# Buffering of the expert activation's linear term between the Scalar, Vector and Pool engines

A Trainium2 kernel in raw Bass, reviewed for correctness before it was run.

## The reference

~~~python
import numpy as np
import jax
import jax.numpy as jnp
def _softmax(x, axis=-1):
    return jax.nn.softmax(x, axis=axis)
def _gelu(x):
    return jax.nn.gelu(x, approximate=True)
def _silu(x):
    return jax.nn.silu(x)
def _sigmoid(x):
    return jax.nn.sigmoid(x)
def _layernorm(x, axis=-1, eps=1e-05):
    m = jnp.mean(x, axis=axis, keepdims=True)
    v = jnp.var(x, axis=axis, keepdims=True)
    return (x - m) / jnp.sqrt(v + eps)
def _scatter_add(tgt, idx, src, axis=0):
    return tgt.at[idx].add(src)
def _segment_sum(src, seg, n):
    return jax.ops.segment_sum(src, seg, n)
kernel_name = 'mk_prb_d1_jaxref_r8_3ff0d7'
def setup_inputs(seed: int=0):
    np.random.seed(seed)
    _w = jnp.asarray
    def _L0_attn_setup():
        import jax, jax.numpy as jnp
        import numpy as np
        D_MODEL = 128
        N_HEADS = 16
        N_GROUPS = 4
        D_HEAD = D_MODEL // N_HEADS
        HPG = N_HEADS // N_GROUPS
        B, T = (2, 256)
        def _rope(x):
            t, d = (x.shape[2], x.shape[3])
            pos = jnp.arange(t, dtype=jnp.float32)[:, None]
            freq = jnp.exp(-(jnp.arange(0, d, 2, dtype=jnp.float32) / d) * jnp.log(jnp.float32(10000.0)))
            angle = pos * freq
            cos, sin = (jnp.cos(angle), jnp.sin(angle))
            xe, xo = (x[..., ::2], x[..., 1::2])
            re = xe * cos - xo * sin
            ro = xe * sin + xo * cos
            return jnp.stack([re, ro], axis=-1).reshape(x.shape)
        key = jax.random.key(seed)
        ks = jax.random.split(key, 10)
        s = 0.02
        return {'x': jax.random.normal(ks[0], (B, T, D_MODEL), dtype=jnp.float32), 'Wq': jax.random.normal(ks[1], (D_MODEL, D_MODEL), dtype=jnp.float32) * s, 'bq': jax.random.normal(ks[2], (D_MODEL,), dtype=jnp.float32) * s, 'Wk': jax.random.normal(ks[3], (D_MODEL, N_GROUPS * D_HEAD), dtype=jnp.float32) * s, 'bk': jax.random.normal(ks[4], (N_GROUPS * D_HEAD,), dtype=jnp.float32) * s, 'Wv': jax.random.normal(ks[5], (D_MODEL, N_GROUPS * D_HEAD), dtype=jnp.float32) * s, 'bv': jax.random.normal(ks[6], (N_GROUPS * D_HEAD,), dtype=jnp.float32) * s, 'Wo': jax.random.normal(ks[7], (D_MODEL, D_MODEL), dtype=jnp.float32) * s, 'bo': jax.random.normal(ks[8], (D_MODEL,), dtype=jnp.float32) * s}
    _L0_attn_in = _L0_attn_setup()
    def _L0_ffn_setup():
        import jax, jax.numpy as jnp
        import numpy as np
        B, S, H, DFF, E, K = (2, 256, 128, 256, 8, 2)
        def _moe(x, Wg, W1, b1, W2, b2, W3, b3):
            Bm, Sm, Hm = x.shape
            xt = x.reshape(-1, Hm)
            gout = xt @ Wg.T
            topv, topi = jax.lax.top_k(gout, K)
            w = jax.nn.softmax(topv, axis=-1)
            comb = jnp.einsum('tke,tk->te', jax.nn.one_hot(topi, E, dtype=x.dtype), w)
            g = jnp.einsum('th,efh->etf', xt, W1) + b1[:, None, :]
            v = jnp.einsum('th,efh->etf', xt, W2) + b2[:, None, :]
            h = jax.nn.silu(g) * v
            eo = jnp.einsum('etf,ehf->eth', h, W3) + b3[:, None, :]
            out = jnp.einsum('eth,te->th', eo, comb)
            return out.reshape(Bm, Sm, Hm)
        key = jax.random.key(seed)
        ks = jax.random.split(key, 8)
        sc_h = 1.0 / np.sqrt(H)
        sc_f = 1.0 / np.sqrt(DFF)
        x = jax.random.normal(ks[0], (B, S, H), dtype=jnp.float32)
        Wg = jax.random.uniform(ks[1], (E, H), jnp.float32, -sc_h, sc_h)
        W1 = jax.random.uniform(ks[2], (E, DFF, H), jnp.float32, -sc_h, sc_h)
        b1 = jax.random.uniform(ks[3], (E, DFF), jnp.float32, -sc_h, sc_h)
        W2 = jax.random.uniform(ks[4], (E, DFF, H), jnp.float32, -sc_h, sc_h)
        b2 = jax.random.uniform(ks[5], (E, DFF), jnp.float32, -sc_h, sc_h)
        W3 = jax.random.uniform(ks[6], (E, H, DFF), jnp.float32, -sc_f, sc_f)
        b3 = jax.random.uniform(ks[7], (E, H), jnp.float32, -sc_f, sc_f)
        return {'x': x, 'Wg': Wg, 'W1': W1, 'b1': b1, 'W2': W2, 'b2': b2, 'W3': W3, 'b3': b3}
    _L0_ffn_in = _L0_ffn_setup()
    _d = {'L0_attn_x': _L0_attn_in['x'], 'L0_attn_Wq': _L0_attn_in['Wq'], 'L0_attn_bq': _L0_attn_in['bq'], 'L0_attn_Wk': _L0_attn_in['Wk'], 'L0_attn_bk': _L0_attn_in['bk'], 'L0_attn_Wv': _L0_attn_in['Wv'], 'L0_attn_bv': _L0_attn_in['bv'], 'L0_attn_Wo': _L0_attn_in['Wo'], 'L0_attn_bo': _L0_attn_in['bo'], 'L0_ffn_Wg': _L0_ffn_in['Wg'], 'L0_ffn_W1': _L0_ffn_in['W1'], 'L0_ffn_b1': _L0_ffn_in['b1'], 'L0_ffn_W2': _L0_ffn_in['W2'], 'L0_ffn_b2': _L0_ffn_in['b2'], 'L0_ffn_W3': _L0_ffn_in['W3'], 'L0_ffn_b3': _L0_ffn_in['b3']}
    _x0 = _d['L0_attn_x']
    _d['L0_attn_x'] = jax.random.normal(jax.random.fold_in(jax.random.key(seed), 1), (2, 1024, 128), dtype=_x0.dtype)
    del _x0
    return _d
def reference(L0_attn_x, L0_attn_Wq, L0_attn_bq, L0_attn_Wk, L0_attn_bk, L0_attn_Wv, L0_attn_bv, L0_attn_Wo, L0_attn_bo, L0_ffn_Wg, L0_ffn_W1, L0_ffn_b1, L0_ffn_W2, L0_ffn_b2, L0_ffn_W3, L0_ffn_b3):
    def _L0_attn_ref(x, Wq, bq, Wk, bk, Wv, bv, Wo, bo):
        import jax, jax.numpy as jnp
        import numpy as np
        D_MODEL = 128
        N_HEADS = 16
        N_GROUPS = 4
        D_HEAD = D_MODEL // N_HEADS
        HPG = N_HEADS // N_GROUPS
        B, T = (2, 256)
        def _rope(x):
            t, d = (x.shape[2], x.shape[3])
            pos = jnp.arange(t, dtype=jnp.float32)[:, None]
            freq = jnp.exp(-(jnp.arange(0, d, 2, dtype=jnp.float32) / d) * jnp.log(jnp.float32(10000.0)))
            angle = pos * freq
            cos, sin = (jnp.cos(angle), jnp.sin(angle))
            xe, xo = (x[..., ::2], x[..., 1::2])
            re = xe * cos - xo * sin
            ro = xe * sin + xo * cos
            return jnp.stack([re, ro], axis=-1).reshape(x.shape)
        b, t, _ = x.shape
        q = (x @ Wq + bq).reshape(b, t, N_HEADS, D_HEAD).transpose(0, 2, 1, 3)
        k = (x @ Wk + bk).reshape(b, t, N_GROUPS, D_HEAD).transpose(0, 2, 1, 3)
        v = (x @ Wv + bv).reshape(b, t, N_GROUPS, D_HEAD).transpose(0, 2, 1, 3)
        k = jnp.repeat(k, HPG, axis=1)
        v = jnp.repeat(v, HPG, axis=1)
        q = _rope(q)
        k = _rope(k)
        scale = jnp.float32(np.sqrt(D_HEAD))
        scores = jnp.einsum('bhtd,bhsd->bhts', q, k) / scale
        causal = jnp.tril(jnp.ones((t, t), dtype=bool))
        scores = jnp.where(causal, scores, -jnp.inf)
        probs = jax.nn.softmax(scores, axis=-1)
        attn = jnp.einsum('bhts,bhsd->bhtd', probs, v)
        out = attn.transpose(0, 2, 1, 3).reshape(b, t, N_HEADS * D_HEAD)
        return out @ Wo + bo
    def _L0_ffn_ref(x, Wg, W1, b1, W2, b2, W3, b3):
        import jax, jax.numpy as jnp
        import numpy as np
        B, S, H, DFF, E, K = (2, 256, 128, 256, 8, 2)
        def _moe(x, Wg, W1, b1, W2, b2, W3, b3):
            Bm, Sm, Hm = x.shape
            xt = x.reshape(-1, Hm)
            gout = xt @ Wg.T
            topv, topi = jax.lax.top_k(gout, K)
            w = jax.nn.softmax(topv, axis=-1)
            comb = jnp.einsum('tke,tk->te', jax.nn.one_hot(topi, E, dtype=x.dtype), w)
            g = jnp.einsum('th,efh->etf', xt, W1) + b1[:, None, :]
            v = jnp.einsum('th,efh->etf', xt, W2) + b2[:, None, :]
            h = jax.nn.silu(g) * v
            eo = jnp.einsum('etf,ehf->eth', h, W3) + b3[:, None, :]
            out = jnp.einsum('eth,te->th', eo, comb)
            return out.reshape(Bm, Sm, Hm)
        return _moe(x, Wg, W1, b1, W2, b2, W3, b3)
    x = L0_attn_x
    xn = _layernorm(x, axis=-1)
    x = x + _L0_attn_ref(xn, L0_attn_Wq, L0_attn_bq, L0_attn_Wk, L0_attn_bk, L0_attn_Wv, L0_attn_bv, L0_attn_Wo, L0_attn_bo) + _L0_ffn_ref(xn, L0_ffn_Wg, L0_ffn_W1, L0_ffn_b1, L0_ffn_W2, L0_ffn_b2, L0_ffn_W3, L0_ffn_b3)
    return x
_drawn_inputs = setup_inputs
def setup_inputs(seed=0):
    import zlib
    import numpy as np
    out = dict(_drawn_inputs(seed))
    spreads = {}
    factors = {'L0_attn_Wq': 8.0,
     'L0_attn_bq': 8.0,
     'L0_attn_Wk': 8.0,
     'L0_attn_bk': 8.0,
     'L0_attn_Wv': 8.0,
     'L0_attn_bv': 8.0,
     'L0_attn_Wo': 8.0,
     'L0_attn_bo': 2.709,
     'L0_ffn_b1': 8.0,
     'L0_ffn_b2': 8.0,
     'L0_ffn_b3': 4.187}
    for name, (base, spread) in spreads.items():
        noise = np.random.default_rng([zlib.crc32(name.encode()), seed]).standard_normal(out[name].shape)
        drawn = base * np.exp(spread * noise) if base else spread * noise
        out[name] = jnp.asarray(drawn.astype(out[name].dtype))
    for name, factor in factors.items():
        out[name] = (out[name] * factor).astype(out[name].dtype)
    return out
~~~

## The kernel before

This version failed with a data race:

~~~text
RaceCondition: Single-core race (core 0)
WRITE(zz) without proper synchronization with prior op WRITE(zz) which is Activation instruction #24, but this WRITE is only synchronized with Activation instructions through #21.
Prior Instruction I-834 : ACT Activation out=[dt.float32@zz_set:[[512, 128], [1, 256]]] in=[dt.float32@bank6_set:[[512, 128], [1, 256]], dt.float32@half_b1_set:[[4, 128], [1, 1]], 0.5, 0] func=ActivationFunctionType.Identity  update:S[act_made]++1
Current Instruction I-840 : ACT Activation out=[dt.float32@zz_set:[[512, 128], [1, 256]]] in=[dt.float32@bank5_set:[[512, 128], [1, 256]], dt.float32@half_b1_set:[[4, 128], [1, 1]], 0.5, 0] func=ActivationFunctionType.Identity  update:S[act_made]++1
~~~

Parts that the change does not touch are left out, as marked.

~~~python
from contextlib import ExitStack
import concourse.bass as bass
from concourse import mybir
ALU = mybir.AluOpType
ACT = mybir.ActivationFunctionType
F32 = mybir.dt.float32
F32R = mybir.dt.float32r
BF16 = mybir.dt.bfloat16
AX_X = mybir.AxisListType.X
P = 128
B, T, D = 2, 1024, 128
HEADS, GROUPS, DH = 16, 4, 8
HPG = HEADS // GROUPS
E, DFF = 8, 256
TB = T // P
NTB = B * TB
NG = B * GROUPS
EPS = 1e-5
MASKED = -1e30
PARTS = 3
M_ROW = PARTS * PARTS * DH
PACK = {}
# ... lines 23 to 27 left out
PACK_N = _at
CONST = {}
# ... lines 30 to 34 left out
CONST_N = _at
CONST_FIRST = CONST["cosq"][0]
UNITS = 36
STEPS = 10
STEP_PARTS = [
# ... lines 40 to 50 left out
P_UNITS = []
STEP_LAST_UNIT = []
STEP_OF_UNIT = []
# ... lines 54 to 70 left out
HAS_DIAGONAL = [any(t0 == j * P for j, t0, n in parts) for parts in STEP_PARTS]
MASKS = sum(HAS_DIAGONAL)
S_UNITS = []
# ... lines 74 to 81 left out
RING_PER_GROUP = UNITS + 3
CHUNKS = 8
CHUNK = B * T // CHUNKS
POSITIONS = 40
PV_AT = {5: 0, 9: 1, 11: 2, 15: 3, 19: 4, 22: 5, 26: 6, 30: 7, 33: 8, 35: 9}
EVAC_AT = {12: 0, 36: 1}
OT_AT = {14: 0, 38: 1}
M_AT = 33
MOE_ITEMS = []
for _c in range(CHUNKS):
    MOE_ITEMS += [(_c, "up0"), (_c, "up1")] + ([(_c - 1, "down")] if _c else [])
MOE_ITEMS.append((CHUNKS - 1, "down"))
MOE_INDEX = {_item: _i for _i, _item in enumerate(MOE_ITEMS)}
def _spread(first, last, n):
    at = {}
    span = last - first + 1
    for i in range(n):
        at.setdefault(first + i * span // n, []).append(i)
    return at
S_AT = _spread(2, 31, UNITS)
P_AT = _spread(0, 33, UNITS)
MOE_AT = {}
for _i, _item in enumerate(MOE_ITEMS):
    MOE_AT.setdefault(min(_i * 33 // 21, 35) if _i < 23 else 38, []).append(_item)
H_LATER = 1
FIRST_MOE_AT = {_p: [MOE_ITEMS[_i] for _i in _which] for _p, _which in _spread(0, UNITS - 3, len(MOE_ITEMS)).items()}
FIRST_UP_LATER, FIRST_DOWN_LATER = 3, 2
Q1_MAKE_AT = (0, 8)
Q1_ROPE_AT = (3, 10)
Q1_PART_AT = (13, 17, 21)
def up_count(c, f):
    return 2 * c + f + 1
TAIL_AT = {0: [("comb", 0, 0)], 2: [("comb", 0, 1)], 4: [("comb", 0, 2)], 6: [("comb", 0, 3)], 8: [("turn", 0, 0)],
           10: [("turn", 0, 1)], 12: [("project", 0, 0)], 14: [("project", 0, 1)], 20: [("turn", 1, 0)],
           23: [("project", 1, 0)]}
TAIL_END = [("turn", 1, 1), ("project", 1, 1)]
TAIL_INDEX = {}
_i = 0
for _p in range(POSITIONS):
    for _w in TAIL_AT.get(_p, []) + ([("outputs", 1, OT_AT[_p])] if _p in OT_AT else []):
        TAIL_INDEX[_w] = _i
        _i += 1
for _w in TAIL_END:
    TAIL_INDEX[_w] = _i
    _i += 1
def attention_and_experts(nc, x, pack, const, wa, wd, zrow, out):
    q_dram = nc.dram_tensor("q_parts", (NG, PARTS, DH, HPG * T), BF16).ap()
    k_dram = nc.dram_tensor("k_parts", (NG, PARTS, DH, T), BF16).ap()
    with ExitStack() as ctx:
        def sb(name, shape, dt=F32):
            return ctx.enter_context(nc.sbuf_tensor(name, shape, dt))
        def sem(name):
            return ctx.enter_context(nc.semaphore(name))
        pk = sb("pk", [P, PACK_N])
        cn = sb("cn", [P, CONST_N])
        xs = sb("xs", [P, NTB, D])
        junk = xs[:, :, :].rearrange("p (n i) c -> p n (i c)", n=4)
        acc = sb("acc", [P, NTB, D])
        stats = sb("stats", [P, NTB, 6])
        meanvar = sb("meanvar", [P, NTB, 2])
        rstd = sb("rstd", [P, NTB])
        deviation = sb("deviation", [P, NTB])
        xT = sb("xT", [P, B * T])
        xh = sb("xh", [P, B * T], F32R)
        xl = sb("xl", [P, B * T], F32R)
        q_part = sb("q_part", [P, PARTS, T], BF16)
        krope_a = sb("krope_a", [P, 512])
        krope_b = sb("krope_b", [P, 512])
        k_part = sb("k_part", [P, PARTS, 512], BF16)
        qs = sb("qs", [P, 2, HPG * T], BF16)
        ks = sb("ks", [P, 2, T], BF16)
        vt = sb("vt", [P, NG, TB, 32])
        vcur = sb("vcur", [P, 2, TB, 32])
        pt = sb("pt", [P, 4, HPG * 512])
        rope_a, rope_b = pt[:, 3, 0:T], pt[:, 3, T:2 * T]
        mx = sb("mx", [P, HPG, TB])
        mx_a = sb("mx_a", [P, HPG, 4])
        mx_b = sb("mx_b", [P, HPG, 4])
        mrow = sb("mrow", [HPG * TB, PARTS, P], BF16)
        mres = sb("mres", [HPG * TB, 2, P])
        o_t = sb("o_t", [P, 2, 512])
        rl = sb("rl", [P, 2, 16])
        on = sb("on", [P, TB, NG // 2, 2 * HPG * DH])
        xn = sb("xn", [P, NTB, D])
        on_t = xn[:, :, :].rearrange("p (b i) c -> p b i c", b=B)
        gate = sb("gate", [P, NTB, E])
        gtmp = sb("gtmp", [P, 5, NTB, E])
        gcol = sb("gcol", [P, 6, NTB])
        comb = sb("comb", [P, E, NTB])
        comb_cur = sb("comb_cur", [P, 2, NTB])
        comb_t = sb("comb_t", [E, B * T])
        w_raw = sb("w_raw", [P, 2, 2 * DFF + 4])
        w_h = sb("w_h", [P, 2, 2 * DFF], F32R)
        w_l = sb("w_l", [P, 2, 2 * DFF], F32R)
        w_down = sb("w_down", [P, 2, 2 * D])
        half_b1 = sb("half_b1", [P, 2, 2])
        th = sb("th", [P, 2, 2, CHUNK])
        zz = sb("zz", [P, 2, CHUNK])
        h_part = sb("h_part", [P, 2, CHUNK])
        hh = sb("hh", [P, 2, 2, CHUNK])
        bank = [ctx.enter_context(nc.psum_tensor(f"bank{i}", [P, 512], F32)) for i in range(8)]
        p_bank = bank[0:2]
        r_bank = bank[2:5]
        o_bank = bank[5]
        m_bank = [bank[6], bank[7], bank[5]]
        def pkc(name, rows=P):
            a, b = PACK[name]
            return pk[0:rows, a:b]
        def cnc(name):
            a, b = CONST[name]
            return cn[:, a:b]
        ident = cnc("ident")
        x_loaded = [sem(f"x_loaded{b}") for b in range(B)]
        pack_loaded = sem("pack_loaded")
        const_loaded = sem("const_loaded")
        tables_loaded = sem("tables_loaded")
        var_due = sem("var_due")
        deviation_done = sem("deviation_done")
        xn_done = sem("xn_done")
        xT_made = sem("xT_made")
        xT_done = sem("xT_done")
        xh_done = sem("xh_done")
        xl_done = sem("xl_done")
        q_made = sem("q_made")
        q_taken = sem("q_taken")
        k_made = sem("k_made")
        k_taken = sem("k_taken")
        vg_made = sem("vg_made")
        part_due = sem("part_due")
        part_done = sem("part_done")
        q_stored = [sem(f"q_stored{b}") for b in range(B)]
        q_first = sem("q_first")
        k_stored = [sem(f"k_stored{b}") for b in range(B)]
        gate_due = sem("gate_due")
        gate_exp = sem("gate_exp")
        v_made = sem("v_made")
        comb_done = sem("comb_done")
        acc_begun = sem("acc_begun")
        cleared = sem("cleared")
        own = sem("own")
        stack_loaded = sem("stack_loaded")
        v_loaded = sem("v_loaded")
        w_loaded = [sem(f"w_loaded{par}") for par in range(2)]
        w_split = sem("w_split")
        comb_copied = sem("comb_copied")
        m_loaded = sem("m_loaded")
        minus_loaded = sem("minus_loaded")
        p_full = sem("p_full")
        exp_done = sem("exp_done")
        mask_done = sem("mask_done")
        pv_step = sem("pv_step")
        o_copied = sem("o_copied")
        r_full = sem("r_full")
        r_free = sem("r_free")
        mx_done = sem("mx_done")
        mrow_done = sem("mrow_done")
        up_made = sem("up_made")
        act_made = sem("act_made")
        factor_made = sem("factor_made")
        h_begun = sem("h_begun")
        h_made = sem("h_made")
        down_made = sem("down_made")
        acc_added = sem("acc_added")
        stored = sem("stored")
        P_CREDIT, R_CREDIT, PT_CREDIT, O_CREDIT, ACC_CREDIT = 2, 3, 4, 1, 2
        waited = sem("waited")
        STACK_DMAS = PARTS + 1 + 1
        PART_BASE = {"q0": 0, "k": 2 * PARTS, "q1": 3 * PARTS}
        block = ctx.enter_context(nc.Block())
        def wait_apart(eng, semaphore, value):
            eng.wait_ge(semaphore, value)
            eng.sem_inc(waited, 1)
        @block.sync
        def _(sp):
            def load_stack(m, par):
                for a in range(PARTS):
                    r = a * PARTS * DH
                    sp.dma_start(qs[r:r + PARTS * DH, par, :],
                                 q_dram[bass.ds(m, 1), a].to_broadcast([PARTS, DH, HPG * T])).then_inc(stack_loaded, 16)
                sp.dma_start(ks[0:M_ROW, par, :],
                             k_dram[bass.ds(m, 1)].rearrange("o a d t -> o (a d) t")
                             .to_broadcast([PARTS, PARTS * DH, T])).then_inc(stack_loaded, 16)
                sp.dma_start(qs[M_ROW:M_ROW + PARTS, par, :], zrow[0:PARTS, :]).then_inc(stack_loaded, 16)
            def load_v(m, par):
                sp.dma_start(vcur[:, par].rearrange("p j c -> p (j c)"),
                             vt[:, bass.ds(m, 1)].rearrange("p o j c -> p (o j c)")).then_inc(v_loaded, 16)
            def load_expert(m, par):
                sp.dma_start(w_raw[:, par, :], wa[bass.ds(m, 1)].rearrange("o p c -> (o p) c")).then_inc(w_loaded[par], 16)
                sp.dma_start(w_down[:, par, :], wd[bass.ds(m, 1)].rearrange("o p c -> (o p) c")).then_inc(w_loaded[par], 16)
            def load_maxima(m, par):
                sp.wait_ge(mrow_done, m + 1)
                for c in range(PARTS):
                    sp.dma_start(qs[M_ROW + c:M_ROW + c + 1, par, :], mrow[:, c, :]).then_inc(m_loaded, 16)
            def group(n, half, experts):
                sp.wait_ge(exp_done, n * UNITS + P_CREDIT)
# ... lines 277 to 320 left out
            load_maxima(0, 0)
            with sp.Fori(0, NG // 2 - 1) as k:
                for half in range(2):
                    group(2 * k + half, half, True)
            group(NG - 2, 0, False)
            for b in range(B):
                for i in range(2):
                    sp.wait_ge(r_free, NG * RING_PER_GROUP + TAIL_INDEX["project", b, i] + 1 + R_CREDIT)
                    sp.dma_start(out[b, 512 * i:512 * (i + 1)].rearrange("(i p) c -> p i c", p=P),
                                 acc[:, TB * b + 4 * i:TB * b + 4 * i + 4, :]).then_inc(stored, 16)
            sp.wait_ge(stored, 16 * B * 2)
        @block.gpsimd
        def _(pool):
            def split_expert(m, par, turn):
                wait_apart(pool, w_loaded[par], 32 * (turn + 1))
                pool.tensor_copy(w_h[:, par, :], w_raw[:, par, 0:2 * DFF]).then_inc(w_split, 1)
                pool.tensor_scalar(half_b1[:, par, :], w_raw[:, par, 2 * DFF:2 * DFF + 2], 0.5, None, ALU.mult)\
                    .then_inc(w_split, 1)
                pool.wait_ge(w_split, 3 * m + 1)
                pool.tensor_tensor(w_l[:, par, :], w_raw[:, par, 0:2 * DFF], w_h[:, par, :].bitcast(F32),
                                   ALU.subtract).then_inc(w_split, 1)
            def tokens_weights(m, par):
                pool.tensor_copy(comb_cur[:, par, :], comb[:, bass.ds(m, 1), :].rearrange("p o i -> p (o i)"))\
                    .then_inc(comb_copied, 1)
            def mask(n, half, s):
                wait_apart(pool, exp_done, n * UNITS + STEP_LAST_UNIT[s] + 1 + P_CREDIT)
                width = sum(w for _, _, w in STEP_PARTS[s])
                c = 0
                for _, _, w in STEP_PARTS[s]:
                    v = pt[:, (half * STEPS + s) % 4, 0:HPG * width].rearrange("p (h c) -> p h c", h=HPG)[:, :, c:c + P]
                    ins = pool.affine_select(out=v, in_=v, compare_op=ALU.is_ge, fill=0.0, base=0,
                                             pattern=[[0, HPG], [1, P]], channel_multiplier=-1)
                    c += w
                ins.then_inc(mask_done, 1)
            def expert_h(m, c, f):
                h = hh[:, c % 2, f, :]
                pool.wait_ge(factor_made, m * 2 * CHUNKS + up_count(c, f))
                pool.tensor_tensor(h_part[:, f, :], th[:, c % 2, f, :], h, ALU.mult).then_inc(h_begun, 1)
                pool.wait_ge(h_begun, m * 2 * CHUNKS + up_count(c, f))
                pool.tensor_tensor(h, h_part[:, f, :], h, ALU.add).then_inc(h_made, 1)
            def group(n, half, front, k=None):
                for pos in range(POSITIONS):
                    for s in range(STEPS):
                        if STEP_LAST_UNIT[s] in P_AT.get(pos, []) and HAS_DIAGONAL[s]:
                            mask(n, half, s)
                    if front:
                        for c, kind in MOE_AT.get(pos - H_LATER, []):
                            if kind != "down":
                                expert_h(n + 1, c, int(kind[2]))
                    if k is not None and pos == 12:
                        split_expert(n + 2, half, k + 1)
                        tokens_weights(n + 2, half)
                if front:
                    for pos in range(POSITIONS - H_LATER, POSITIONS):
                        assert all(kind == "down" for c, kind in MOE_AT.get(pos, []))
            pool.memset(qs[:, :, :].bitcast(F32), 0.0).then_inc(cleared, 1)
            pool.memset(ks[:, :, :].bitcast(F32), 0.0).then_inc(cleared, 1)
            pool.memset(vt[:, :, :, :], 0.0).then_inc(cleared, 1)
            pool.wait_ge(cleared, 3)
            pool.memset(vt[:, :, :, DH:DH + 1], 1.0).then_inc(cleared, 1)
            for b in range(B):
                pool.wait_ge(x_loaded[b], 16)
            pool.wait_ge(pack_loaded, 16)
            pool.tensor_tensor(acc[:, :, :], xs[:, :, :], pkc("bo").unsqueeze(1).to_broadcast([P, NTB, D]), ALU.add)\
                .then_inc(acc_begun, 1)
            for i in range(4):
                pool.wait_ge(xh_done, i + 1)
                pool.tensor_tensor(xl[:, 512 * i:512 * (i + 1)], xT[:, 512 * i:512 * (i + 1)],
                                   xh[:, 512 * i:512 * (i + 1)].bitcast(F32), ALU.subtract).then_inc(xl_done, 1)
            for e in range(2):
                split_expert(e, e, 0)
            pool.wait_ge(comb_done, 1)
            for e in range(2):
                tokens_weights(e, e)
            for c in range(CHUNKS):
                for f in range(2):
                    expert_h(0, c, f)
            with pool.Fori(0, NG // 2 - 1) as k:
                for half in range(2):
                    group(2 * k + half, half, True, k)
            group(NG - 2, 0, True)
            group(NG - 1, 1, False)
        @block.scalar
        def _(act):
            def exp_unit(n, half, u):
                s = STEP_OF_UNIT[u]
                first = STEP_LAST_UNIT[s - 1] + 1 if s else 0
                if u == first:
                    act.wait_ge(pv_step, n * STEPS + s + 1)
                act.wait_ge(p_full, n * UNITS + u + 1)
                at = (u - first) * 512
                nc.scalar.activation(pt[:, (half * STEPS + s) % 4, at:at + 512], p_bank[u % 2][:, :], ACT.Exp)\
                    .then_inc(exp_done, 1)
            def expert_act(m, par, c, f, banks=2):
                act.wait_ge(up_made, m * 2 * CHUNKS + 2 * c + f + 1)
                src = m_bank[MOE_INDEX[c, f"up{f}"] % banks][:, 0:CHUNK]
                nc.scalar.activation(th[:, c % 2, f, :], src, ACT.Tanh, bias=half_b1[:, par, f:f + 1], scale=0.5)
                nc.scalar.activation(zz[:, f, :], src, ACT.Identity, bias=half_b1[:, par, f:f + 1], scale=0.5)\
                    .then_inc(act_made, 1)
            def copy_outputs(n, x):
                act.wait_ge(pv_step, n * STEPS + (3, STEPS)[x] + PT_CREDIT)
                nc.scalar.copy(o_t[:, x, :], o_bank[:, :]).then_inc(o_copied, 1)
            def group(n, half, front):
                for pos in range(POSITIONS):
                    for u in P_AT.get(pos, []):
                        exp_unit(n, half, u)
                    if front:
                        for c, kind in MOE_AT.get(pos, []):
                            if kind != "down":
                                expert_act(n + 1, 1 - half, c, int(kind[2]))
                    if pos in EVAC_AT:
                        copy_outputs(n, EVAC_AT[pos])
            act.dma_start(cn[:, 0:CONST_FIRST], const[:, 0:CONST_FIRST]).then_inc(const_loaded, 16)
            act.dma_start(cn[:, CONST_FIRST:CONST_N], const[:, CONST_FIRST:CONST_N]).then_inc(tables_loaded, 16)
            act.sem_inc(exp_done, P_CREDIT)
            act.sem_inc(o_copied, O_CREDIT)
            for b in range(B):
                act.wait_ge(var_due, b + 1)
                nc.scalar.activation(deviation[:, TB * b:TB * (b + 1)], rstd[:, TB * b:TB * (b + 1)], ACT.Sqrt)\
                    .then_inc(deviation_done, 1)
            for i in range(4):
                act.wait_ge(xT_made, i + 1)
                nc.scalar.copy(xT[:, 512 * i:512 * (i + 1)], bank[i][:, :]).then_inc(xT_done, 1)
            for i in range(4):
                nc.scalar.copy(xh[:, 512 * i:512 * (i + 1)], bank[i][:, :]).then_inc(xh_done, 1)
            def round_q(b, a):
                for c in range(2):
                    act.wait_ge(part_due, PART_BASE[f"q{b}"] + 2 * a + c + 1)
                    half = slice(512 * c, 512 * (c + 1))
                    nc.scalar.copy(q_part[:, a, half], rope_a[:, half]).then_inc(part_done, 1)
            for a in range(PARTS):
                round_q(0, a)
            for a in range(PARTS):
                act.wait_ge(part_due, PART_BASE["k"] + a + 1)
                nc.scalar.copy(k_part[:, a, :], krope_a[:, :]).then_inc(part_done, 1)
            act.wait_ge(gate_due, 1)
            nc.scalar.activation(gcol[:, 3, :], gcol[:, 2, :], ACT.Exp).then_inc(gate_exp, 1)
            for u in range(UNITS):
                for c, kind in FIRST_MOE_AT.get(u, []):
                    if kind != "down":
                        expert_act(0, 0, c, int(kind[2]), 3)
                if u - 1 in Q1_PART_AT:
                    a = Q1_PART_AT.index(u - 1)
                    if a == 0:
                        act.wait_ge(q_first, 16 * PARTS)
                        act.wait_ge(q_stored[0], 16 * (GROUPS - 1) * PARTS)
                    round_q(1, a)
            with act.Fori(0, NG // 2 - 1) as k:
                for half in range(2):
                    group(2 * k + half, half, True)
            group(NG - 2, 0, True)
            group(NG - 1, 1, False)
        @block.vector
        def _(dve):
            steps = [0]
            def link(ins):
                ins.then_inc(own, 1)
                steps[0] += 1
                dve.wait_ge(own, steps[0])
            ring = {}
            def score_unit(m, u, r):
                wait_apart(dve, r_full, m_ring(m) + r + 1)
                b = r_bank[r % len(r_bank)]
                for h, i, s0, w, c in S_UNITS[u]:
                    src = b[:, c:c + w]
                    if i < 4:
                        dst = mx[:, h, i:i + 1]
                    else:
                        dst = (mx_b if s0 else mx_a)[:, h, i - 4:i - 3]
                    if s0 + w == (i + 1) * P:
                        ins = dve.tensor_tensor_reduce(junk[:, r % len(r_bank), c:c + w], src, cnc("mask")[:, 512 - w:512],
                                                       1.0, MASKED, ALU.add, ALU.max, dst)
                    else:
                        ins = dve.tensor_reduce(dst, src, AX_X, ALU.max)
                ins.then_inc(r_free, 1)
            def m_ring(m):
                return m * RING_PER_GROUP
            def group_maxima(m):
                dve.wait_ge(r_free, m_ring(m) + ring["last_score"] + 1 + R_CREDIT)
                dve.tensor_tensor(mx[:, :, 4:8], mx_a[:, :, :], mx_b[:, :, :], ALU.max).then_inc(mx_done, 1)
            def maxima_rows(m, r, taken=1):
                dve.wait_ge(r_full, m_ring(m) + r + 1)
                src = r_bank[r % len(r_bank)][0:HPG * TB, 0:P]
                base = 3 * m
                dve.tensor_copy(mrow[:, 0, :], src).then_inc(mstep, 1)
                dve.wait_ge(mstep, base + 1)
                dve.tensor_tensor(mres[:, 0, :], src, mrow[:, 0, :], ALU.subtract).then_inc(r_free, taken)
                dve.wait_ge(r_free, m_ring(m) + r + taken + R_CREDIT)
                dve.tensor_copy(mrow[:, 1, :], mres[:, 0, :]).then_inc(mstep, 1)
                dve.wait_ge(mstep, base + 2)
                dve.tensor_tensor(mres[:, 1, :], mres[:, 0, :], mrow[:, 1, :], ALU.subtract).then_inc(mstep, 1)
                dve.wait_ge(mstep, base + 3)
                dve.tensor_copy(mrow[:, 2, :], mres[:, 1, :]).then_inc(mrow_done, 1)
            mstep = sem("mstep")
            rlstep = sem("rlstep")
            def outputs(m, r, n, k, half, x):
                dve.wait_ge(r_full, m_ring(m) + r + 1)
                src = r_bank[r % len(r_bank)][:, :].rearrange("p (i h c) -> p i h c", i=4, h=HPG)
                flat = r_bank[r % len(r_bank)][:, :].rearrange("p (q c) -> p q c", c=32)
                dve.reciprocal(rl[:, x, :], flat[:, :, DH]).then_inc(rlstep, 1)
                dve.wait_ge(rlstep, 2 * n + x + 1)
                dst = on[:, 4 * x:4 * x + 4, bass.ds(k, 1), 32 * half:32 * half + 32]
                dst = dst.rearrange("p i o (h d) -> p (i o) h d", h=HPG)
                inv = rl[:, x, :].rearrange("p (i h) -> p i h", i=4).unsqueeze(3).to_broadcast([P, 4, HPG, DH])
                dve.tensor_tensor(dst, src[:, :, :, 0:DH], inv, ALU.mult).then_inc(r_free, 1)
            def expert_factor(m, par, c, f, banks):
                dve.wait_ge(act_made, m * 2 * CHUNKS + up_count(c, f))
                dve.scalar_tensor_tensor(out=hh[:, c % 2, f, :],
                                         in0=m_bank[MOE_INDEX[c, f"up{f}"] % banks][:, CHUNK:2 * CHUNK],
                                         scalar=w_raw[:, par, 2 * DFF + 2 + f:2 * DFF + 3 + f], in1=zz[:, f, :],
                                         op0=ALU.add, op1=ALU.mult).then_inc(factor_made, 1)
            def expert_add(m, par, c, banks):
                if c == 0:
                    dve.wait_ge(comb_copied, m + 1)
                dve.wait_ge(down_made, m * CHUNKS + c + 1)
                for i in range(2):
                    t = 2 * c + i
                    ins = dve.scalar_tensor_tensor(out=acc[:, t, :], in0=m_bank[MOE_INDEX[c, "down"] % banks][:, D * i:D * (i + 1)],
                                                   scalar=comb_cur[:, par, t:t + 1], in1=acc[:, t, :],
                                                   op0=ALU.mult, op1=ALU.add)
                ins.then_inc(acc_added, 1)
            def moe(m, par, items, banks=2):
                for c, kind in items:
                    if kind == "down":
                        expert_add(m, par, c, banks)
                    else:
                        expert_factor(m, par, c, int(kind[2]), banks)
            def due(pos):
                return ([w for w in MOE_AT.get(pos - 2, []) if w[1] != "down"]
                        + [w for w in MOE_AT.get(pos - 1, []) if w[1] == "down"])
            def group(n, k, half, front):
                m = n + 1
                r = 0
                for pos in range(POSITIONS):
                    if front:
                        moe(m, 1 - half, due(pos))
                    if front:
                        for u in S_AT.get(pos, []):
                            score_unit(m, u, r)
                            ring["last_score"] = r
                            r += 1
                        if pos == M_AT - 1:
                            group_maxima(m)
                        if pos == M_AT:
                            maxima_rows(m, r)
                            r += 1
                    if pos in OT_AT:
                        outputs(m, r, n, k, half, OT_AT[pos])
                        r += 1
                if front:
                    for pos in (POSITIONS, POSITIONS + 1):
                        moe(m, 1 - half, due(pos))
            dve.sem_inc(r_free, R_CREDIT)
            dve.sem_inc(acc_added, ACC_CREDIT)
            for b in range(B):
                lo, hi = b * TB, (b + 1) * TB
                dve.wait_ge(x_loaded[b], 16)
                for i in range(lo, hi):
                    ins = dve.bn_stats(stats[:, i, :], xs[:, i, :])
                link(ins)
                for i in range(lo, hi):
                    ins = dve.bn_aggr(meanvar[:, i, :], stats[:, i, :])
                link(ins)
                dve.tensor_scalar(rstd[:, lo:hi], meanvar[:, lo:hi, 1], EPS, None, ALU.add).then_inc(var_due, 1)
                dve.wait_ge(deviation_done, b + 1)
                link(dve.reciprocal(rstd[:, lo:hi], deviation[:, lo:hi]))
                for i in range(lo, hi):
                    ins = dve.tensor_scalar(xn[:, i, :], xs[:, i, :], meanvar[:, i, 0:1], rstd[:, i:i + 1],
                                            ALU.subtract, ALU.mult)
                ins.then_inc(xn_done, 1)
            dve.wait_ge(pack_loaded, 16)
            dve.wait_ge(const_loaded, 16)
            def rope(dst_a, dst_b, made, at, bank_q, bank_r, bias, bias_r, cos, sin):
                dve.wait_ge(made, at)
                dve.scalar_tensor_tensor(out=dst_a, in0=bank_q[:, :], scalar=pkc(bias), in1=cos, op0=ALU.add,
                                         op1=ALU.mult)
                return dve.scalar_tensor_tensor(out=dst_b, in0=bank_r[:, :], scalar=pkc(bias_r), in1=sin,
                                                op0=ALU.add, op1=ALU.mult)
            def rope_q(b, c, bank_q, bank_r):
                half = slice(512 * c, 512 * (c + 1))
                rope(rope_a[:, half], rope_b[:, half], q_made, 2 * b + c + 1, bank_q, bank_r, "bq", "bqr",
                     cnc("cosq")[:, half], cnc("sinq")[:, half]).then_inc(q_taken, 1)
            def part_q(b, a):
                for c in range(2):
                    half = slice(512 * c, 512 * (c + 1))
                    if a == 0:
                        dve.wait_ge(q_taken, 2 * b + c + 1)
                        other = rope_b[:, half]
                    else:
                        dve.wait_ge(part_done, PART_BASE[f"q{b}"] + 2 * (a - 1) + c + 1)
                        other = q_part[:, a - 1, half]
                    dve.tensor_tensor(rope_a[:, half], rope_a[:, half], other, ALU.subtract if a else ALU.add)\
                        .then_inc(part_due, 1)
            dve.wait_ge(tables_loaded, 16)
            for c in range(2):
                rope_q(0, c, bank[4 + c], bank[6 + c])
            for a in range(PARTS):
                part_q(0, a)
            rope(krope_a[:, :], krope_b[:, :], k_made, 1, bank[0], bank[1], "bk", "bkr", cnc("cosk"), cnc("sink"))\
                .then_inc(k_taken, 1)
            dve.wait_ge(k_taken, 1)
            dve.tensor_tensor(krope_a[:, :], krope_a[:, :], krope_b[:, :], ALU.add).then_inc(part_due, 1)
            for a in range(PARTS - 1):
                dve.wait_ge(part_done, PART_BASE["k"] + a + 1)
                dve.tensor_tensor(krope_a[:, :], krope_a[:, :], k_part[:, a, :], ALU.subtract).then_inc(part_due, 1)
            for b in range(B):
                dve.wait_ge(vg_made, b + 1)
                if b == 0:
                    dve.wait_ge(cleared, 4)
                src = bank[2 + b][:, 0:TB * 40].rearrange("p (j c) -> p j c", c=40)
                for g in range(GROUPS):
                    ins = dve.tensor_tensor(vt[:, GROUPS * b + g, :, 0:DH], src[:, :, DH * g:DH * (g + 1)],
                                            pkc("bv")[:, DH * g:DH * (g + 1)].unsqueeze(1).to_broadcast([P, TB, DH]),
                                            ALU.add)
                dve.tensor_copy(gate[:, TB * b:TB * (b + 1), :], src[:, :, 32:40]).then_inc(v_made, 1)
            dve.wait_ge(v_made, 2)
            def col(i):
# ... lines 638 to 685 left out
            def tail(r, what):
                kind, b, i = what
                dve.wait_ge(r_full, m_ring(NG) + r + 1)
                src = r_bank[r % len(r_bank)]
                if kind == "comb":
                    ins = dve.tensor_copy(comb_t[:, 512 * i:512 * (i + 1)], src[0:E, :])
                elif kind == "turn":
                    ins = dve.tensor_copy(on_t[:, b, 4 * i:4 * i + 4, :].rearrange("p i c -> p (i c)"), src[:, :])
                else:
                    dst = acc[:, TB * b + 4 * i:TB * b + 4 * i + 4, :].rearrange("p i c -> p (i c)")
                    ins = dve.tensor_tensor(dst, dst, src[:, :], ALU.add)
                ins.then_inc(r_free, 1)
            m = NG
# ... lines 699 to 710 left out
        def _(pe):
# ... lines 712 to 773 left out
            def moe(m, par, items, banks=2):
                for c, kind in items:
                    if kind != "down":
# ... lines 777 to 779 left out
                        dst = free_bank(m, c, kind, banks)
                        tok = slice(CHUNK * c, CHUNK * (c + 1))
                        for i in range(2):
                            w = slice(DFF * i + P * f, DFF * i + P * (f + 1))
                            for a, (wt, xt) in enumerate(((w_h, xh), (w_h, xl), (w_l, xh))):
                                mm = pe.matmul(dst[:, CHUNK * i:CHUNK * (i + 1)], wt[:, par, w], xt[:, tok],
                                               start=(a == 0), stop=(a == 2))
                        mm.then_inc(up_made, 1)
# ... lines 788 to 897 left out
def _tables():
# ... lines 899 to 904 left out
    sin = np.repeat(np.sin(angle), 2, axis=1).T * np.tile(np.array([-1, 1], np.float32), DH // 2)[:, None]
    scale = np.float32(1) / np.sqrt(np.float32(DH))
    c[:, slice(*CONST["cosq"])] = np.tile(cos, (HEADS, 1)) * scale
    c[:, slice(*CONST["sinq"])] = np.tile(sin, (HEADS, 1)) * scale
    for name, t in (("cosk", cos), ("sink", sin)):
        halves = [np.tile(t[:, 512 * (i % 2):512 * (i % 2) + 512], (GROUPS, 1)) for i in range(4)]
# ... lines 911 to 917 left out
def kernel(**inputs):
# ... lines 919 to 926 left out
    wide = {"Wq": a["Wq"], "Wqr": a["Wq"][:, swap], "Wk": a["Wk"], "Wkr": a["Wk"][:, swap[:32]],
            "Wvg": np.concatenate([a["Wv"], a["Wg"].T], axis=1), "bq": a["bq"][:, None], "bqr": a["bq"][swap][:, None],
            "bk": np.tile(a["bk"], 4)[:, None], "bkr": np.tile(a["bk"][swap[:32]], 4)[:, None],
            "bv": np.tile(a["bv"][None], (P, 1)), "Wo": a["Wo"], "bo": np.tile(a["bo"][None], (P, 1))}
# ... lines 931 to 942 left out
    args = [nc.dram_tensor(n, v.shape, _mybir.dt.from_np(v.dtype), kind="ExternalInput").ap()
            for n, v in arrays.items()]
    args.append(nc.dram_tensor("out_x", (B, T, D), F32, kind="ExternalOutput").ap())
# ... lines 946 to 948 left out
~~~

## The change

The kernel computes SiLU as z(1 + tanh z) with z = (g + b1)/2. The Scalar engine writes tanh z to `th` and z to `zz`, the Vector engine forms (v + b2)·z in `hh`, and Pool finishes h. The first expert runs its up-projections over three PSUM banks, so the Scalar engine can start a chunk before the Vector engine has finished the one before it. The change gives `zz` a slot per chunk parity, like `th` and `hh`, so that each half of a chunk keeps its own z until it has been used.

~~~diff
--- before.py
+++ after.py
@@ -175,9 +175,9 @@
         w_l = sb("w_l", [P, 2, 2 * DFF], F32R)
         w_down = sb("w_down", [P, 2, 2 * D])
         half_b1 = sb("half_b1", [P, 2, 2])
         th = sb("th", [P, 2, 2, CHUNK])
-        zz = sb("zz", [P, 2, CHUNK])
+        zz = sb("zz", [P, 2, 2, CHUNK])
         h_part = sb("h_part", [P, 2, CHUNK])
         hh = sb("hh", [P, 2, 2, CHUNK])
         bank = [ctx.enter_context(nc.psum_tensor(f"bank{i}", [P, 512], F32)) for i in range(8)]
         p_bank = bank[0:2]
@@ -414,9 +414,9 @@
             def expert_act(m, par, c, f, banks=2):
                 act.wait_ge(up_made, m * 2 * CHUNKS + 2 * c + f + 1)
                 src = m_bank[MOE_INDEX[c, f"up{f}"] % banks][:, 0:CHUNK]
                 nc.scalar.activation(th[:, c % 2, f, :], src, ACT.Tanh, bias=half_b1[:, par, f:f + 1], scale=0.5)
-                nc.scalar.activation(zz[:, f, :], src, ACT.Identity, bias=half_b1[:, par, f:f + 1], scale=0.5)\
+                nc.scalar.activation(zz[:, c % 2, f, :], src, ACT.Identity, bias=half_b1[:, par, f:f + 1], scale=0.5)\
                     .then_inc(act_made, 1)
             def copy_outputs(n, x):
                 act.wait_ge(pv_step, n * STEPS + (3, STEPS)[x] + PT_CREDIT)
                 nc.scalar.copy(o_t[:, x, :], o_bank[:, :]).then_inc(o_copied, 1)
@@ -526,9 +526,9 @@
             def expert_factor(m, par, c, f, banks):
                 dve.wait_ge(act_made, m * 2 * CHUNKS + up_count(c, f))
                 dve.scalar_tensor_tensor(out=hh[:, c % 2, f, :],
                                          in0=m_bank[MOE_INDEX[c, f"up{f}"] % banks][:, CHUNK:2 * CHUNK],
-                                         scalar=w_raw[:, par, 2 * DFF + 2 + f:2 * DFF + 3 + f], in1=zz[:, f, :],
+                                         scalar=w_raw[:, par, 2 * DFF + 2 + f:2 * DFF + 3 + f], in1=zz[:, c % 2, f, :],
                                          op0=ALU.add, op1=ALU.mult).then_inc(factor_made, 1)
             def expert_add(m, par, c, banks):
                 if c == 0:
                     dve.wait_ge(comb_copied, m + 1)
~~~

## The check

The check is the build for the chip, then a run in the instruction-level simulator with its race detector on. The run must end, and the outputs must be finite and agree with the reference within bounds. The ways it can end:

A. it passes
B. a data race: two accesses to the same memory (SBUF, PSUM or DRAM) that nothing orders, a PSUM bank conflict among them
C. a semaphore race: a wait that different increments can meet, or an increment or clear that is not ordered with a wait and can change what the wait sees
D. deadlock or hang: instructions wait on each other for ever, whether the build finds the cycle, the simulator stops, or the run times out
E. NaN or inf turns up in an output or on the way
F. wrong values: finite, but they differ from the reference by more than the check allows
G. a read of memory that was never written or still holds another tile's data, or an access out of bounds
H. the build refuses the kernel: no space, an operand or instruction that the hardware rules do not allow, or a check of the builder such as low-precision accumulation
I. the chip stops the program with an error

## The review, before the run

**`zz`, the changed buffer.** ACT writes it in `expert_act`, and DVE reads it in `expert_factor` after `dve.wait_ge(act_made, m * 2 * CHUNKS + up_count(c, f))`. ACT issues (c, f) in the order in which `up_count` numbers them, so that read after write is ordered. All three uses moved together: the allocation, the ACT output and the DVE `in1`. `c` and `f` are Python integers, so `zz[:, c % 2, f, :]` is [128, 256].

**Why the old form raced.** With `banks=3` the indices are (0,up0)=0, (0,up1)=1 and (1,up0)=2, in bank6, bank7 and bank5. Chunk 1's first up-projection had a bank of its own, so it waited for nothing that followed chunk 0's activation. Now (1,up0) writes `zz[1,0]`, which is a first use.

**Next reuse: (2,up0) overwrites `zz[0,0]`.** `MOE_ITEMS` puts (0,down) at index 4, before (2,up0) at index 5.
- The down-projection consumes `hh`, so PE must wait on `h_made` for chunk 0.
- Pool raises `h_made` after `pool.wait_ge(factor_made, ...)`, and DVE raises `factor_made` after `act_made`.
- PE therefore issues (2,up0) after ACT's old write and DVE's old read. ACT's wait on `up_made` carries that order back.

The bank wait gives the same answer: index 5 reuses bank5 from index 2, whose factor is the third DVE factor. The pattern holds for every later c.

**Between experts.** (0,up0) of expert m+1 reuses the slot of (6,up0) of expert m. In PE order it follows (7,down) of expert m, which needs all 16 h halves. With two banks in the loop the order is tighter still.

**`th` and `hh`.** Both have the same parity and the same chain. The Tanh has no increment of its own, but the Identity that follows it on ACT has one.

**`h_part`, indexed by f only.** Pool alone uses it. Before (c+1,0) overwrites it, Pool has waited on `h_begun` of (c,1), which is issued after the add of (c,0). This is safe.

**PSUM.** DVE reads columns 256 to 511 of a bank only after `act_made`, hence after ACT's read of columns 0 to 255. ACT and DVE do not meet in one bank there. Expert 0 ends with (7,up1) in bank6, (6,down) in bank7 and (7,down) in bank5, which is `o_bank`. The first PV is at position 5, after (0,up1) of expert 1 at position 1. If `free_bank` waits there for the last `acc_added`, bank5 is free by then. That helper is not shown.

**Progress in the first phase.** Items sit at positions 0, 1, 2, 4, 5, 7, 8, 9, 11, 12 and so on, and DVE takes ups three positions later.
- Index 3 at position 4 needs the factor of index 0, at DVE position 3.
- Index 5 at position 7 needs index 2, at DVE position 5.
- Index 6 at position 8 needs index 3, at DVE position 7.
- (0,down) at position 5 needs (0,up1), at DVE position 4.

Each need lies at least one position back. In the loop, index 2 at position 3 needs DVE position 2, and index 3 at position 4 needs DVE position 3. No cycle appears, and the change adds no wait.

**Semaphores.** No count changes. `act_made`, `factor_made` and `h_made` each rise 16 per expert, as their waits assume.

**Space.** `zz` grows from 2 to 4 KiB per partition. Adding up the allocations, with about 780 columns for `pk` and 3720 for `cn`, gives about 195 KiB. The Trainium skill's SBUF page puts about 208 KiB in reach on trn2.

**Numerics.** zz·(1 + tanh zz) equals silu(g + b1) with `half_b1` = b1/2 and `scale=0.5`. Values are unchanged.

**Least trust.** The hidden `free_bank` and the handover from three banks to two deserve the least trust, bank5 as `o_bank` above all. The earlier run stopped at the second chunk of expert 0, so it does not show that the later part is clean.

Chances: A 0.74, B 0.11, C 0.03, D 0.03, E 0.01, F 0.04, G 0.01, H 0.02, I 0.01.

Forecast: A

## The result

The version passed the check.

## Why

**What the two runs decide.** The change touches only `zz`: its shape, the ACT output and the DVE `in1`. No wait and no increment changed. The earlier version stopped on two ACT writes of `zz`, and this version passes. The pair pins the cause on the missing second slot.

**Which trips collided.** The tool names bank6 as the source of the prior write and bank5 as the source of the current one. Bank5 is an up-projection source only when `expert_act` gets `banks=3`, which is expert 0. There the `up0` items sit at indices 0, 2, 5, 8 and on to 20. Modulo 3 this is 0 once and then always 2, so among them only (0,up0) reads bank6. The `up1` indices are 1, 3, 6 and so on, and none of them falls on bank5. The current write is therefore an `up0`, and the prior write of its slot is (0,up0). The first `up0` in bank5 is index 2, (1,up0).

**Why nothing ordered them.** (1,up0) had a bank that no earlier item of expert 0 had used. The one wait on ACT, `act.wait_ge(up_made, m * 2 * CHUNKS + 2 * c + f + 1)`, therefore carried no news of the read of `zz` by DVE. By the tool's account, program order on ACT did not count as synchronization of the two writes. The loss could have been real: DVE might still have been due to read z of chunk 0.

**Why the new form holds.** `zz[:, c % 2, f, :]` gives (1,up0) a slot of its own. The next write of `zz[:, 0, 0, :]` is (2,up0), index 5.
- (0,down), index 4, precedes it on PE and consumes both halves of `hh` for chunk 0. That needs Pool's `h_made`, which follows `factor_made`, which follows `act_made`.
- Index 5 also takes bank5 again from index 2, whose DVE read follows that of (0,up0).
- ACT's wait on `up_made` then brings this order back to ACT.

The PE waits, and the calls that fix the order of items on PE, are among the lines left out. The pass agrees with them being there.

**Read after write.** `dve.wait_ge(act_made, m * 2 * CHUNKS + up_count(c, f))` counts the Identity that wrote this very slot. The Tanh before it carries no increment, and the run accepts the Identity's increment as covering `th` too.

**The two-bank loop.** There index 2 takes index 0's bank and index 3 takes index 1's. A wait for the bank would therefore order even a single slot per half. This is read from the code; the earlier run stopped before it.

**Small slips (not run).**
- Indexing `zz` by `par` in place of `c % 2` would put (0,up0) and (1,up0) of expert 0 in one slot again.
- Letting ACT write slot `c % 2` while DVE reads slot `(c + 1) % 2` would give DVE the other chunk's z, or memory never written on the first trip.

**Space.** The added 2 KiB per partition fits, since the build accepted it.

**Not settled.** The runs do not show which of the two chains, bank or `hh`, the detector relied on. Nor do they show whether the handover of bank5 to the attention outputs has any slack.

## On a chip

The pass shows order and values in the simulator, not on hardware. The Trainium skill's page "ScalarE: Activation LUTs" says that the chip evaluates functions such as `exp` and `tanh` by fitted cubics with an error budget per function; nothing shown compares the outputs on a chip with the bounds.

## The review in hindsight

The forecast was right. The step that decided it was to follow the first reuse of a slot rather than the first use: "PE therefore issues (2,up0) after ACT's old write and DVE's old read. ACT's wait on `up_made` carries that order back." It also gave a second, independent chain through bank5, and explained why three banks exposed the old form, which matches the bank numbers in the tool text.

Both chains end in PE waits that are among the lines left out. The review marked `free_bank` as hidden, but wrote "PE must wait on `h_made`" as an inference from what the data needs. The pass agrees with that inference, though no printed line proves it. Its caution that the earlier run says nothing about the later part of the kernel was sound.

## What to carry to other kernels

When a producer gains a PSUM bank, look again at every SBUF buffer downstream: an order that used to come from waiting for the bank may be gone. For each slot, find the next write of the same slot and name the wait that brings the last read back to the writer's engine. Two writes by one engine can still be reported as unordered, as the earlier run shows, so in-order issue alone should not be counted on.
